# A change to a kernel

A Trainium2 kernel in raw Bass for eight cores. Each change is traced through the code before it is run; then its result is given, and at the end why.

## The inputs

From the reference program:

~~~python
kernel_name = 'mk_seq_preln_d1_jaxref_2048_7141a3'
~~~

The reference program's inputs, by name, type and shape, before any split over the cores:

~~~text
L0_attn_x: float32 [1, 16384, 2048]
L0_attn_W: float32 [2048, 2048]
L0_attn_lam_logit: float32 [4]
L0_attn_eta: float32 [4]
L0_attn_gamma: float32 [2048]
L0_attn_beta: float32 [2048]
L0_ffn_SU_ug: float32 [2048]
L0_ffn_SU_dp: float32 [8192]
L0_ffn_Wscale_ug: float32 [16384]
L0_ffn_Wscale_dp: float32 [2048]
L0_ffn_W_up: float32 [8192, 2048]
L0_ffn_W_gate: float32 [8192, 2048]
L0_ffn_W_down: float32 [2048, 8192]
~~~

## The kernel

This version passes the check below. Parts that the changes do not touch are left out, as marked.

~~~python
import numpy as np
import contextlib
import concourse.bass as bass
import concourse.mybir as mybir
from concourse.bass_utils import run_bass_kernel_spmd
F32 = mybir.dt.float32
BF16 = mybir.dt.bfloat16
AF = mybir.ActivationFunctionType
ALU = mybir.AluOpType
NCORE = 8
T = 2048
D = 2048
J = 8192
TC = T // 128
DC = D // 128
JC = J // 128
PREV = (NCORE - 1) * TC
NX = PREV + TC
NB = D // 64
NS = 4 * JC
EPS = 1e-5
# ... lines 22 to 28 stand in the diff
        tiles.append(("O", j))
# ... lines 30 to 32 left out
OWN_AT = [n for n, (kind, _) in enumerate(XTILES) if kind == "O"]
# ... lines 34 to 42 stand in the diff
    xown = nc.dram_tensor("xown", [T, D], F32, kind="ExternalInput")
    wzT = nc.dram_tensor("wzT", [D, D], F32, kind="ExternalInput")
    wug = nc.dram_tensor("wug", [2 * JC, 128, DC * 128], F32, kind="ExternalInput")
    wdn = nc.dram_tensor("wdn", [NB, 128, JC * 64], F32, kind="ExternalInput")
# ... lines 47 to 50 left out
    gammain = nc.dram_tensor("gammain", [1, D], F32, kind="ExternalInput")
    betain = nc.dram_tensor("betain", [1, D], F32, kind="ExternalInput")
# ... lines 53 to 55 left out
    v_dram = nc.dram_tensor("v_dram", [4, 128, JC, 512], BF16, kind="Internal")
    wdh_dram = nc.dram_tensor("wdh_dram", [NB, 128, JC, 64], BF16, kind="Internal")
    top = contextlib.ExitStack()
    def sem(name):
        return top.enter_context(nc.semaphore(name))
    def sb(name, shape, dt=F32):
        return top.enter_context(nc.sbuf_tensor(name, shape, dt))
    def ps(stack, name, shape, dt=F32):
        return stack.enter_context(nc.psum_tensor(name, shape, dt))
# ... lines 65 to 67 left out
    s_p = [sem(f"s_p{i}") for i in range(RING)]
    s_o = [sem("s_o0"), sem("s_o1")]
# ... lines 70 to 79 stand in the diff
    s_x2 = [sem(f"s_x2{i}") for i in range(8)]
    s_y = [sem(f"s_y{i}") for i in range(8)]
    pe_x = sem("pe_x")
    pe_xt = sem("pe_xt")
    pe_z = sem("pe_z")
    pe_cl = sem("pe_cl")
    pe_h = sem("pe_h")
    pe_ut = sem("pe_ut")
    pe_uh = sem("pe_uh")
    pe_gate = sem("pe_gate")
    pe_up = sem("pe_up")
# ... lines 91 to 99 left out
    dv_clm = sem("dv_clm")
    dv_hbn = sem("dv_hbn")
    dv_hmv = sem("dv_hmv")
    dv_hg = sem("dv_hg")
    dv_x2 = sem("dv_x2")
    dv_ut = sem("dv_ut")
    dv_uh = sem("dv_uh")
    dv_bu = sem("dv_bu")
    dv_v = sem("dv_v")
# ... lines 109 to 115 left out
    ac_ex = sem("ac_ex")
# ... lines 117 to 128 stand in the diff
    gp_rs = sem("gp_rs")
    gp_w4 = sem("gp_w4")
    gp_xb = sem("gp_xb")
# ... lines 132 to 134 left out
    h128_s = cpc_s[:, 0:128]
    i128b_s = cpc_s[:, 128:256]
    lnl = sb("lnl", [128, 5])
    nhalf = sb("nhalf", [128, 2])
# ... lines 139 to 146 stand in the diff
    mv = sb("mv", [128, 2 * NX])
    rs = sb("rs", [128, 4])
    rso = sb("rso", [128, TC])
    veps = sb("veps", [128, 2])
    bst = [sb(f"bst{i}", [128, 24]) for i in range(3)]
    vscT = sb("vscT", [128, JC])
# ... lines 153 to 161 stand in the diff
    xb = at("xb", [128, D], BF16, 124 * K)
    z = [at(f"z{j}", [128, D], BF16, (128 + 4 * j) * K) for j in range(TC)]
# ... lines 164 to 174 left out
    dec = [at(f"dec{k}", [128, 128], F32, (148 + k) * K) for k in range(4)]
    cpa_s = at("cpa_s", [128, 10 + PREV], F32, 152 * K)
# ... lines 177 to 218 stand in the diff
        col = 64 + 16 * ("sum", "ssq", "m2", "sqm", "var", "veps", "hrs", "xrs", "nb").index(name) + j
        return mv[:, col:col + 1]
    def wr_mov(i, k):
        return wr[i][:, :].rearrange("p (b c d) -> p b c d", b=8, c=4)[:, :, k, :]
    def wh_product(n, part):
# ... lines 224 to 232 stand in the diff
            pe.wait_ge(s_p[i % RING], 16 * (i // RING + 1))
# ... lines 234 to 237 left out
            pe.matmul(pp[:, 64:68], ones[:, :], w8b[i % 8][:, 4:8],
                      start=False, stop=(i == PREV - 1)).then_inc(pe_x, 1)
        def own_transposes(j, half):
            pe.wait_ge(ac_xb, j + 1)
            if 2 * j + half:
                pe.wait_ge(ac_xt, 2 * j + half)
            for c in range(8 * half, 8 * half + 8):
                ins = pe.transpose(pt[:, (c % 8) * 128:(c % 8 + 1) * 128],
                                   xb[:, c * 128:(c + 1) * 128], i128b_s)
            ins.then_inc(pe_xt, 1)
# ... lines 248 to 290 left out
        for s in range(4):
            for c in range(DC):
                ins = pe.matmul(pcl[s][0:68, :], pppad[:, c * 68:(c + 1) * 68],
# ... lines 294 to 346 stand in the diff
                return
# ... lines 348 to 350 left out
                pe.wait_ge(ac_wh, m - 1)
# ... lines 352 to 393 stand in the diff
                if dq == 0 and quad % 2 == 0:
                    pe.wait_ge(s_vp[quad // 2], 16 * (tb + 1))
                pe.wait_ge(s_wr[n % 8], 16 * (n // 8 + 1))
                for k in range(4):
                    c = quad * 4 + k
                    for t in range(4):
                        ins = pe.matmul(pd[grp % 2][t][:, :],
                                        vb[tb % 2][:, c * 512 + t * 128:c * 512 + (t + 1) * 128],
                                        wr_mov(n % 8, k), start=(c == 0), stop=(c == JC - 1))
                ins.then_inc(pe_q, 1)
    def dve_program(dv):
        steps = [0]
        def step(ins):
            steps[0] += 1
            ins.then_inc(dv_step, 1)
# ... lines 409 to 449 left out
        for n, (kind, i) in enumerate(XTILES):
# ... lines 451 to 460 left out
            ins.then_inc(dv_bn, 1)
# ... lines 462 to 466 left out
        dv.wait_ge(pe_x, PREV)
        dv.tensor_copy(csum[:, :], pp[:, 64:68]).then_inc(dv_cs, 1)
        dv.wait_ge(dv_cs, 1)
        dv.tensor_sub(pppad[:, :].rearrange("p (c m) -> p c m", m=68)[:, :, 64:68],
                      pp[:, 0:64].rearrange("p (c k) -> p c k", k=4),
                      csum[:, :].rearrange("p (o k) -> p o k", o=1).broadcast_to([128, DC, 4])
                      ).then_inc(dv_pp, 1)
# ... lines 474 to 521 stand in the diff
        def wh_op(b, k):
            lvl, sub = k // 2, k % 2
            src = (win, wbp, wbq, wbp, wbq, wbp)[lvl]
            dst = (wbp, wbq, wbp, wbq, wbp, wbf[b % 2])[lvl]
            lo, hi = halves(src, 1 << lvl)
            out = halves(dst, 1 << lvl)[sub]
            if sub == 0:
                if lvl == 0:
                    dv.wait_ge(s_wdn, 16 * (b + 1))
                if lvl == 5 and b >= 2:
                    dv.wait_ge(pe_wh, 8 * (b - 1))
                if b or lvl:
                    dv.wait_ge(dv_bf, 12 * b + 2 * lvl)
                dv.tensor_add(out, lo, hi).then_inc(dv_bf, 1)
            elif lvl == 0:
                dv.tensor_sub(out, lo, hi).then_inc(dv_raw, 1)
                dv.wait_ge(dv_raw, b + 1)
                dv.sem_inc(dv_bf, 1)
            elif lvl == 5:
                dv.tensor_sub(out, lo, hi).then_inc(dv_wh, 1)
                dv.wait_ge(dv_wh, b + 1)
                dv.sem_inc(dv_bf, 1)
# ... lines 544 to 577 stand in the diff
                for k in ((0,), (1,), (2, 3, 4), (5, 6, 7), (8, 9, 10, 11))[m % 5]:
                    wh_op(m // 5, k)
        dv.wait_ge(s_wsd, 16)
        for grp in range(16):
            dq = grp % 4
            dv.wait_ge(pe_q, 16 * (grp + 1))
            for t in range(4):
# ... lines 585 to 587 left out
                dv.tensor_mul(ye[t][:, :], pd[grp % 2][t][:, :],
                              wsd_b[:, dq * 512:(dq + 1) * 512]).then_inc(dv_t, 1)
# ... lines 590 to 594 left out
    def act_program(ac):
        ac.dma_start(out=cpa_s[:, :], in_=cpain[:, :]).then_inc(s_lam, 16)
        ac.dma_start(out=cpc_s[:, :], in_=cpcin[:, :]).then_inc(s_const, 16)
        ac.dma_start(out=cpb_s[:, :], in_=cpbin[:, :]).then_inc(s_const, 16)
        ac.dma_start(out=ex_s[:, :], in_=exin[:, :]).then_inc(s_const, 16)
# ... lines 600 to 629 left out
        def own_z(j, q):
# ... lines 631 to 635 left out
            ac.activation(z[j][:, q * 512:(q + 1) * 512], pz[m % 2][:, :], AF.Identity,
                          scale=rso[:, j:j + 1]).then_inc(ac_z, 1)
        for j in range(TC):
# ... lines 639 to 644 left out
                own_z(j - 1, 3)
# ... lines 646 to 686 stand in the diff
            if m is None:
                return
            b, i = m // 8, m % 8
            ac.wait_ge(pe_wh, m + 1)
            if b >= 2 and i == 0:
# ... lines 692 to 729 stand in the diff
            if n >= 8:
                ac.wait_ge(s_y[n % 8], 16 * (n // 8))
# ... lines 732 to 738 stand in the diff
            tb, dq, t = n // 16, n // 4 % 4, n % 4
            r = (tb * 4 + t) * 128
            ac.wait_ge(dv_y, n + 1)
            ac.dma_start(out=yout[r:r + 128, dq * 512:(dq + 1) * 512],
                         in_=xe[n % 8][:, :]).then_inc(s_y[n % 8], 16)
# ... lines 744 to 747 left out
        for i in range(8):
# ... lines 749 to 786 stand in the diff
                         ).then_inc(s_vp[p], 16)
        def load_wr(n):
            dq, quad = n // 16 % 4, n % 16
# ... lines 790 to 830 stand in the diff
            tb, q = n // 64, n % 64
            sy.wait_ge(pe_q, n - 7)
            load_wr(n)
            if tb < 3 and q >= 16 and q % 4 == 0 and q < 48:
                if tb and q == 16:
                    sy.wait_ge(pe_q, 64 * tb)
                load_v(tb + 1, (q - 16) // 4)
    def pool_program(gp):
        steps = [0]
        def step(ins):
            steps[0] += 1
            ins.then_inc(gp_step, 1)
# ... lines 843 to 863 left out
        for p in range(NX // 2):
# ... lines 865 to 871 left out
            for n in (2 * p, 2 * p + 1):
                if XTILES[n][0] == "O":
                    j = XTILES[n][1]
                    gp.tensor_scalar(rso[:, j:j + 1], r[:, n % 2:n % 2 + 1], -1.0, 1.0, ALU.mult,
                                     ALU.mult).then_inc(gp_rs, 1)
# ... lines 877 to 880 left out
                if i >= 8:
                    gp.wait_ge(pe_x, i - 7)
# ... lines 883 to 885 left out
                gp.tensor_scalar(w8b[i % 8][:, 4:8], w8b[i % 8][:, 0:4], mv[:, 2 * n:2 * n + 1],
                                 1.0, ALU.mult, ALU.mult).then_inc(gp_w4, 1)
                if i >= 3 and i + RING - 3 < PREV:
# ... lines 889 to 907 stand in the diff
            wait_step()
            step(gp.tensor_tensor(stat("sqm", j), stat("m2", j), stat("m2", j), ALU.mult))
# ... lines 910 to 912 left out
            step(gp.tensor_tensor(stat("xrs", j), stat("var", j), nhalf[:, 0:1], ALU.pow))
# ... lines 914 to 926 stand in the diff
                gp.wait_ge(ac_wh, 8 * (b + 1))
                gp.dma_start(out=wdh_dram[b, :, :, :].rearrange("q c d -> q (c d)"),
# ... lines 929 to 936 stand in the diff
# ... lines 937 to 969 left out
    wug = np.ascontiguousarray(np.stack([by_j(W_up), by_j(W_gate)], axis=1)
                               ).reshape(2 * JC, 128, DC * 128)
    wdn = np.ascontiguousarray(W_down.reshape(NB, 64, JC, 128).transpose(0, 3, 2, 1)
                               ).reshape(NB, 128, JC * 64)
# ... lines 974 to 1013 left out
~~~

## The check

Each version is built for the chip and then run in the instruction-level simulator with its race detector on. The run must end, and the outputs must be finite and agree with the reference within bounds. A version can fail by a data race, a semaphore race, a deadlock, NaN or inf, wrong values, a read of memory that it has not written, or a refusal by the build. The simulator fills memory that was never written with NaN and refuses most reads of bytes that still belong to an earlier tile.

## Change 1, to the kernel above

~~~diff
--- before.py
+++ after.py
@@ -22,7 +22,7 @@
 SCALE = 64.0
 RING = 11
 FAR = 5.0e5
-WH0 = 8
+WH0 = 32
 def tile_order():
     tiles = []
     for j in range(TC):
@@ -34,9 +34,37 @@
 PREV_AT = [n for n, (kind, _) in enumerate(XTILES) if kind == "P"]
 PERIOD = 7
 Z_BY = [0, 0, 10, 20, 30, 40, 50, 58]
-SLOTS = [(0, 0), (0, 1), (1, 0), (1, 1), (0, 2), (1, 2), (0, 3), (1, 3)]
-SLOTS += [(jc, g) for jc in range(2, JC) for g in range(4)]
-LAST_SLOT = [max(n for n, s in enumerate(SLOTS) if s[0] == jc) for jc in range(JC)]
+def slot_order():
+    slots, visit_of = [], []
+    visits = []
+    def block(jcs, groups):
+        first = len(visits)
+        visits.extend(jcs)
+        for g in groups:
+            for i, jc in enumerate(jcs):
+                slots.append((jc, g))
+                visit_of.append(first + i)
+    for jc in range(8):
+        block([jc], [0])
+    block([8, 9, 10, 11], [0, 1])
+    block([12, 13, 14, 15], [0, 1, 2])
+    block([0, 1], [1, 2, 3])
+    for jc in range(2, 8):
+        block([jc], [1, 2, 3])
+    for jc in range(8, 12):
+        block([jc], [2, 3])
+        block([jc + 4], [3])
+    for jc in range(16, JC):
+        block([jc], [0, 1, 2, 3])
+    return slots, visit_of, visits
+SLOTS, VISIT_OF, VISITS = slot_order()
+LAST_SLOT = [max(n for n, v in enumerate(VISIT_OF) if v == w) for w in range(len(VISITS))]
+SLOT_OF = {s: n for n, s in enumerate(SLOTS)}
+H_AT = {7: 7, 8: 13, 9: 19, 10: 26, 11: 40, 12: 44, 13: 57, 14: 63, 15: 70}
+T_AT = {1: 23, 2: 61, 3: 99}
+U_AT = {1: 31, 2: 69, 3: 107}
+SQ_AT = {5: 6, 6: 12, 7: 19, 8: 25, 9: 30, 10: 37, 11: 56, 12: 70, 13: 73, 14: 77, 15: 94}
+XH_AT = {5: 9, 6: 15, 7: 21, 8: 28, 9: 33, 10: 40, 11: 59, 12: 72, 13: 75, 14: 79, 15: 97}
 def build_nc():
     nc = bass.Bass("TRN2", target_bir_lowering=False)
     xfull = nc.dram_tensor("xfull", [PREV * 128, D], F32, kind="ExternalInput")
@@ -70,10 +98,10 @@
     s_gb = sem("s_gb")
     s_x = [sem(f"s_x{i}") for i in range(3)]
     s_x2st = [sem(f"s_x2st{i}") for i in range(3)]
-    s_wst = [sem(f"s_wst{i}") for i in range(3)]
+    s_wc = [sem(f"s_wc{i}") for i in range(4)]
     s_wdn = sem("s_wdn")
     s_wdh = [sem("s_wdh0"), sem("s_wdh1")]
-    s_vst = [sem("s_vst0"), sem("s_vst1")]
+    s_vst = [sem(f"s_vst{i}") for i in range(4)]
     s_vp = [sem(f"s_vp{i}") for i in range(8)]
     s_wr = [sem(f"s_wr{i}") for i in range(8)]
     s_wsd = sem("s_wsd")
@@ -117,12 +145,12 @@
     ac_xb = sem("ac_xb")
     ac_xt = sem("ac_xt")
     ac_z = sem("ac_z")
+    ac_h = sem("ac_h")
     ac_sq = sem("ac_sq")
     ac_xh = sem("ac_xh")
     ac_ut = sem("ac_ut")
     ac_uh = sem("ac_uh")
     ac_sil = sem("ac_sil")
-    ac_wc = sem("ac_wc")
     ac_wh = sem("ac_wh")
     gp_lam = sem("gp_lam")
     gp_step = sem("gp_step")
@@ -139,8 +167,6 @@
     bmat = sb("bmat", [128, 128], BF16)
     amat = sb("amat", [68, T], BF16)
     clpad = sb("clpad", [128, 132], BF16)
-    pppad = sb("pppad", [128, DC * 68], BF16)
-    ew = sb("ew", [128, 4 * PREV])
     ones = sb("ones", [128, 128], BF16)
     csum = sb("csum", [128, 4])
     w8b = [sb(f"w8b{i}", [128, 8], BF16) for i in range(8)]
@@ -153,9 +179,12 @@
     wsgT = sb("wsgT", [128, JC])
     suT = sb("suT", [128, DC])
     K = 1024
-    arena = nc.sbuf_base
+    arena = nc.sbuf_base + 4096
     def at(name, shape, dt, off):
         return nc.alloc_sbuf_tensor_at(name, shape, dt, offset=arena + off)
+    ew = at("ew", [128, 4 * PREV], F32, -4096)
+    pppad = at("pppad", [128, DC * 68], BF16, -4096 + 16 * PREV)
+    silb = [at(f"silb{i}", [128, 512], F32, -4096 + 2048 * i) for i in range(2)]
     wz = at("wz", [128, DC * D], BF16, 0)
     ring = [at(f"ring{i}", [128, D], BF16, (64 + 4 * i) * K) for i in range(RING)]
     xo = [at(f"xo{i}", [128, D], F32, (108 + 8 * i) * K) for i in range(2)]
@@ -177,42 +206,54 @@
     lam_s = cpa_s[:, 0:10]
     expo_s = cpa_s[:, 10:10 + PREV]
     uT_s = at("uT_s", [128, DC * T], BF16, 0)
-    hg = at("hg", [128, D], F32, 64 * K)
-    xt = [at(f"xt{i}", [128, D], F32, (72 + 8 * i) * K) for i in range(3)]
+    xt3 = [at("xt0", [128, D], F32, 72 * K), at("xt1", [128, D], F32, 64 * K),
+           at("xt2", [128, D], F32, 48 * K)]
+    xt14 = at("xt14", [128, D], F32, 168 * K)
+    hs = [at(f"hs{i}", [128, D], F32, (80 + 8 * i) * K) for i in range(2)]
     xh = [at(f"xh{i}", [128, D], BF16, (96 + 4 * i) * K) for i in range(4)]
     gam_b = at("gam_b", [128, D], F32, 112 * K)
     bet_b = at("bet_b", [128, D], F32, 120 * K)
-    ubf = at("ubf", [128, DC * 512], BF16, 128 * K)
     clm = at("clm", [68, D], BF16, 192 * K)
+    ubf3 = at("ubf3", [128, DC * 512], BF16, 176 * K)
     win = at("win", [128, JC * 64], F32, 64 * K)
     wbp = at("wbp", [128, JC * 64], BF16, 80 * K)
     wbq = at("wbq", [128, JC * 64], BF16, 88 * K)
     wbf = [at(f"wbf{i}", [128, JC * 64], BF16, (96 + 8 * i) * K) for i in range(2)]
     who = [at(f"who{i}", [128, JC * 64], BF16, (112 + 8 * i) * K) for i in range(2)]
-    wst = [at(f"wst{i}", [128, DC * 128], F32, (144 + 8 * i) * K) for i in range(3)]
-    wcb = [at(f"wcb{i}", [128, DC * 128], BF16, (168 + 4 * i) * K) for i in range(4)]
-    vch = [at(f"vch{i}", [128, T], BF16, (184 + 4 * i) * K) for i in range(2)]
-    silb = [at(f"silb{i}", [128, 512], F32, (192 + 2 * i) * K) for i in range(2)]
+    wcb = [at(f"wcb{i}", [128, 2 * DC * 128], BF16, (128 + 8 * i) * K) for i in range(4)]
+    wcb_3 = at("wcb_3", [128, 2 * DC * 128], BF16, 56 * K)
+    vch = [at(f"vch{i}", [128, 512], BF16, (160 + i) * K) for i in range(4)]
+    vch_0 = [at(f"vch_0{i}", [128, 512], BF16, (32 + i) * K) for i in range(4)]
     vb = [at(f"vb{i}", [128, JC * 512], BF16, (64 - 64 * i) * K) for i in range(2)]
-    wr = [at(f"wr{i}", [128, 8 * 4 * 64], BF16, (128 + 4 * i) * K) for i in range(8)]
-    xe = [at(f"xe{i}", [128, 512], F32, (160 + 2 * i) * K) for i in range(8)]
-    ye = [at(f"ye{i}", [128, 512], F32, (176 + 2 * i) * K) for i in range(4)]
-    wsd_b = at("wsd_b", [128, D], F32, 184 * K)
+    wr = [at(f"wr{i}", [128, 8 * 4 * 64], BF16, (164 + 4 * i) * K) for i in range(8)]
+    xe = [at(f"xe{i}", [128, 512], F32, (128 + 2 * i) * K) for i in range(8)]
+    ye = [at(f"ye{i}", [128, 512], F32, (144 + 2 * i) * K) for i in range(4)]
+    wsd_b = at("wsd_b", [128, D], F32, 152 * K)
     with contextlib.ExitStack() as st:
         pp = ps(st, "pp", [128, 512])
         pt = ps(st, "pt", [128, 1024], BF16)
         pz = [ps(st, f"pz{i}", [128, 512]) for i in range(2)]
-        pcl = [ps(st, f"pcl{i}", [128, 512]) for i in range(4)]
+        pcl_b = [ps(st, f"pcl{i}", [128, 512]) for i in range(4)]
+    pcl = [pcl_b[2], pcl_b[3], pcl_b[0], pcl_b[1]]
     with contextlib.ExitStack() as st:
-        put = [ps(st, f"put{i}", [128, 1024], BF16) for i in range(2)]
-        ph = [ps(st, f"ph{i}", [128, 1024]) for i in range(3)]
+        put = [ps(st, f"put{i}", [128, 1024], BF16) for i in range(8)]
     with contextlib.ExitStack() as st:
         bank = [ps(st, f"bank{i}", [128, 512]) for i in range(8)]
-    puh = [bank[0], bank[1]]
+    pg = [bank[2], bank[4]]
+    pu = [bank[3], bank[5]]
+    ph = [bank[6], bank[7]]
     pw = [bank[0], bank[1]]
-    pg = [bank[6], bank[2], bank[4]]
-    pu = [bank[7], bank[3], bank[5]]
-    pd = [[bank[0], bank[1], bank[2], bank[3]], [bank[4], bank[5], bank[6], bank[7]]]
+    pd = [[bank[0], bank[1], bank[6], bank[7]], [bank[2], bank[3], bank[4], bank[5]]]
+    def u_bank(g, i):
+        return (0, 1, 6, 7)[i % 4] if g == 0 else i % 2
+    def u_of(g, c):
+        return uT_s[:, (16 * g + c) * 512:(16 * g + c + 1) * 512]
+    def xt(j):
+        return xt14 if j == 14 else xt3[j % 3]
+    def wcb_of(v):
+        return wcb_3 if v == 3 else wcb[v % 4]
+    def vch_of(n):
+        return vch_0[n] if n < 4 else vch[n % 4]
     def hmv(j):
         return mv[:, 2 * j:2 * j + 2]
     def stat(name, j):
@@ -224,9 +265,9 @@
         b, k = (n - 7 - WH0) // 5, (n - 7 - WH0) % 5
         return 8 * b + 2 * k + part if 0 <= b < NB and k < 4 else None
     def ut_done(g, p):
-        return (16 * g + 2 * p + 2, 0) if g < 3 else (48 + 2 * (p // 2 + 1), 2 * ((p + 1) // 2))
+        return (16 * g + 2 * p - 6, 8) if g else (2 * (p // 2 + 1), 2 * ((p + 1) // 2))
     def uh_done(g, c):
-        return (16 * g + c + 1, 0) if g < 3 else (48 + c // 2 + 1, (c + 1) // 2)
+        return (16 * g + c - 7, 8) if g else (c // 2 + 1, (c + 1) // 2)
     def pe_program(pe):
         def prev_sums(n):
             i = XTILES[n][1]
@@ -294,53 +335,58 @@
                                 wz[:, c * D + s * 512:c * D + (s + 1) * 512], start=False,
                                 stop=(c == DC - 1))
             ins.then_inc(pe_cl, 1)
-        def h_half(n):
-            j, hh = n // 2, n % 2
-            if n < 2:
-                pe.wait_ge(dv_clm, 2 * hh + 2)
-            if n == 1 or n == 2:
-                pe.wait_ge(dv_clm, 4)
-            if n >= 3:
-                pe.wait_ge(dv_hg, n - 2)
-            for s in range(2):
-                e = slice(hh * 1024 + s * 512, hh * 1024 + (s + 1) * 512)
-                q = slice(s * 512, (s + 1) * 512)
-                pe.matmul(ph[n % 3][:, q], bmat[:, :], z[j][:, e], start=True, stop=False)
-                ins = pe.matmul(ph[n % 3][:, q], amat[:, j * 128:(j + 1) * 128], clm[:, e],
-                                start=False, stop=True)
-            ins.then_inc(pe_h, 1)
-        def u_evacuated(done, sems):
-            for want, s in zip(done, sems):
+        def h_part(j, q):
+            m = 4 * j + q
+            if j == 0:
+                pe.wait_ge(dv_clm, q + 1)
+            if m >= 2:
+                pe.wait_ge(ac_h, m - 1)
+            if j == 5 and q < 2:
+                u_evacuated(uh_done(0, DC - 1))
+            e = slice(q * 512, (q + 1) * 512)
+            pe.matmul(ph[m % 2][:, :], bmat[:, :], z[j][:, e], start=True, stop=False)
+            pe.matmul(ph[m % 2][:, :], amat[:, j * 128:(j + 1) * 128], clm[:, e],
+                      start=False, stop=True).then_inc(pe_h, 1)
+        def u_evacuated(done):
+            for want, sm in zip(done, (ac_ut, dv_ut)):
                 if want:
-                    pe.wait_ge(s, want)
+                    pe.wait_ge(sm, want)
+        def uh_evacuated(done):
+            for want, sm in zip(done, (ac_uh, dv_uh)):
+                if want:
+                    pe.wait_ge(sm, want)
         def u_transposes(g, p):
             pe.wait_ge(ac_xh, 4 * g + 4)
-            if p >= 2:
-                u_evacuated(ut_done(g, p - 2), (ac_ut, dv_ut))
-            elif g:
-                u_evacuated(uh_done(g - 1, DC - 2 + p), (ac_uh, dv_uh))
+            if g == 0 and p in (2, 3):
+                pe.wait_ge(ac_h, 20)
+            if g and p < 2:
+                uh_evacuated(uh_done(g - 1, DC - 2 + p))
+            back = 2 if g else 4
+            if p >= back:
+                u_evacuated(ut_done(g, p - back))
             for c in (2 * p, 2 * p + 1):
                 for t in range(4):
                     q = (c % 2) * 512 + t * 128
-                    ins = pe.transpose(put[p % 2][:, q:q + 128], xh[t][:, c * 128:(c + 1) * 128],
-                                       i128b_s)
+                    ins = pe.transpose(put[u_bank(g, p)][:, q:q + 128],
+                                       xh[t][:, c * 128:(c + 1) * 128], i128b_s)
             ins.then_inc(pe_ut, 1)
         def u_hadamard(g, c):
-            u_evacuated(ut_done(g, max(c // 2, 6 + c if c < 2 else 0)), (ac_ut, dv_ut))
-            if c >= 2:
-                u_evacuated(uh_done(g, c - 2), (ac_uh, dv_uh))
-            u0 = c * T + g * 512
-            pe.matmul(puh[c % 2][:, :], h128_s, uT_s[:, u0:u0 + 512],
+            back = 2 if g else 4
+            u_evacuated(ut_done(g, max(c // 2, 8 - back + c if c < back else 0)))
+            if c >= back:
+                uh_evacuated(uh_done(g, c - back))
+            pe.matmul(bank[u_bank(g, c)][:, :], h128_s, u_of(g, c),
                       start=True, stop=True).then_inc(pe_uh, 1)
-        for n in range(2 * TC):
-            h_half(n)
-            g = (n - 12) // 8
-            if n % 8 == 4 and n >= 12:
-                for p in range(8):
-                    u_transposes(g, p)
-            if n % 8 == 6 and n >= 14:
-                for c in range(DC):
-                    u_hadamard((n - 14) // 8, c)
+        for j in range(5):
+            for q in range(4):
+                h_part(j, q)
+        for p in range(8):
+            u_transposes(0, p)
+        for c in range(DC):
+            u_hadamard(0, c)
+        for j in (5, 6):
+            for q in range(4):
+                h_part(j, q)
         def wh_matmul(n, part):
             m = wh_product(n, part)
             if m is None:
@@ -352,42 +398,42 @@
             pe.matmul(pw[part][:, :], h128_s, wbf[b % 2][:, i * 512:(i + 1) * 512],
                       start=True, stop=True).then_inc(pe_wh, 1)
         def beside(n, quarter):
-            if n == 2:
-                u_transposes(3, 2 * quarter)
-                u_transposes(3, 2 * quarter + 1)
-            elif n == 3:
-                for c in range(4 * quarter, 4 * quarter + 4):
-                    u_hadamard(3, c)
-            elif quarter % 2:
+            k = 4 * n + quarter
+            for j, first in H_AT.items():
+                if first <= k < first + 4:
+                    h_part(j, k - first)
+            for g in (1, 2, 3):
+                if T_AT[g] <= k < T_AT[g] + 8:
+                    u_transposes(g, k - T_AT[g])
+                if U_AT[g] <= k < U_AT[g] + 8:
+                    u_hadamard(g, 2 * (k - U_AT[g]))
+                    u_hadamard(g, 2 * (k - U_AT[g]) + 1)
+            if quarter % 2:
                 wh_matmul(n, quarter // 2)
-        def ug_products(out, w, g, n, part, done):
+        def ug_products(out, w, i, g, n, part, done):
             for c in range(DC):
-                ins = pe.matmul(out[:, :], wcb[w][:, c * 128:(c + 1) * 128],
-                                uT_s[:, c * T + g * 512:c * T + (g + 1) * 512],
-                                start=(c == 0), stop=(c == DC - 1))
+                ins = pe.matmul(out[:, :], w[:, (16 * i + c) * 128:(16 * i + c + 1) * 128],
+                                u_of(g, c), start=(c == 0), stop=(c == DC - 1))
                 if c == 7:
                     beside(n, 2 * part)
             ins.then_inc(done, 1)
             beside(n, 2 * part + 1)
         for n, (jc, g) in enumerate(SLOTS):
-            r, w = n % 3, 2 * (jc % 2)
-            pe.wait_ge(ac_wc, 4 * jc + 4)
-            if n < 8:
-                pe.wait_ge(dv_bu, 8 * (g + 1))
-            if n < 3:
-                pe.wait_ge(dv_hg, 30 + n)
-            else:
-                pe.wait_ge(dv_v, n - 2)
-            ug_products(pg[r], w + 1, g, n, 0, pe_gate)
-            ug_products(pu[r], w, g, n, 1, pe_up)
+            v = VISIT_OF[n]
+            pe.wait_ge(s_wc[v % 4], 32 * (v // 4 + 1))
+            pe.wait_ge(dv_bu, 8 * (g + 1))
+            if n >= 2:
+                pe.wait_ge(ac_sil, n - 1)
+            ug_products(pg[n % 2], wcb_of(v), 1, g, n, 0, pe_gate)
+            if n >= 2:
+                pe.wait_ge(dv_v, n - 1)
+            ug_products(pu[n % 2], wcb_of(v), 0, g, n, 1, pe_up)
         pe.wait_ge(ac_wh, 8 * NB)
         for grp in range(16):
             tb, dq = grp // 4, grp % 4
-            if grp == 0:
-                pe.wait_ge(dv_v, NS - 2)
-            elif grp == 1:
+            if grp == 1:
                 pe.wait_ge(dv_v, NS)
-            else:
+            elif grp:
                 pe.wait_ge(dv_t, 4 * (grp - 1))
             for quad in range(16):
                 n = grp * 16 + quad
@@ -474,48 +520,59 @@
         for s in range(4):
             dv.wait_ge(pe_cl, s + 1)
             dv.tensor_copy(clm[:, s * 512:(s + 1) * 512], pcl[s][0:68, :]).then_inc(dv_clm, 1)
-        def u_butterfly(g, k):
-            lvl, sub = k // 2, k % 2
-            own = uT_s[:, :].rearrange("p (c t) -> p c t", t=T)[:, :, g * 512:(g + 1) * 512]
-            tmp = ubf[:, :].rearrange("p (c t) -> p c t", t=512)
-            src, dst = (own, tmp) if lvl % 2 == 0 else (tmp, own)
-            d = 1 << lvl
-            lo, hi = [src.rearrange("p (a two d) t -> p a two d t", two=2, d=d)[:, :, i, :, :]
-                      for i in range(2)]
-            out = dst.rearrange("p (a two d) t -> p a two d t", two=2, d=d)[:, :, sub, :, :]
-            if k == 0:
-                for want, s in zip(uh_done(g, DC - 1), (ac_uh, dv_uh)):
-                    if want:
-                        dv.wait_ge(s, want)
-            if sub == 0 and (g or k):
-                dv.wait_ge(dv_bu, 8 * g + k)
-            (dv.tensor_sub if sub else dv.tensor_add)(out, lo, hi).then_inc(dv_bu, 1)
-        for j in range(TC):
-            for hh in range(2):
-                dv.wait_ge(pe_h, 2 * j + hh + 1)
-                for s in range(2):
-                    i = 2 * hh + s
-                    ins = dv.bn_stats(bst[j % 2][:, 6 * i:6 * i + 6],
-                                      ph[(2 * j + hh) % 3][:, s * 512:(s + 1) * 512])
+        def u_butterfly(g, first, last):
+            own = uT_s[:, g * 8192:(g + 1) * 8192].rearrange("p (c t) -> p c t", t=512)
+            other = uT_s[:, (g + 1) * 8192:(g + 2) * 8192] if g < 3 else ubf3[:, :]
+            tmp = other.rearrange("p (c t) -> p c t", t=512)
+            for k in range(first, last):
+                lvl, sub = k // 2, k % 2
+                src, dst = (own, tmp) if lvl % 2 == 0 else (tmp, own)
+                d = 1 << lvl
+                lo, hi = [src.rearrange("p (a two d) t -> p a two d t", two=2, d=d)[:, :, i, :, :]
+                          for i in range(2)]
+                out = dst.rearrange("p (a two d) t -> p a two d t", two=2, d=d)[:, :, sub, :, :]
+                if k == 0:
+                    for want, sm in zip(uh_done(g, DC - 1), (ac_uh, dv_uh)):
+                        dv.wait_ge(sm, want)
+                    if g == 1:
+                        for i in range(4):
+                            dv.wait_ge(s_vst[i], 16)
+                    if g == 2:
+                        dv.wait_ge(s_x2st[2], 16 * 4)
+                if sub == 0 and (g or k):
+                    dv.wait_ge(dv_bu, 8 * g + k)
+                (dv.tensor_sub if sub else dv.tensor_add)(out, lo, hi).then_inc(dv_bu, 1)
+        def h_sums(j):
+            for q in range(4):
+                dv.wait_ge(ac_h, 4 * j + q + 1)
+                ins = dv.bn_stats(bst[j % 2][:, 6 * q:6 * q + 6],
+                                  hs[j % 2][:, q * 512:(q + 1) * 512])
             ins.then_inc(dv_hbn, 1)
             dv.wait_ge(dv_hbn, j + 1)
             dv.bn_aggr(hmv(j), bst[j % 2][:, :]).then_inc(dv_hmv, 1)
+        def x2_of(j):
             if j == 0:
                 dv.wait_ge(s_gb, 32)
             dv.wait_ge(dv_hmv, j + 1)
-            for hh in range(2):
-                half = slice(hh * 1024, (hh + 1) * 1024)
-                dv.scalar_tensor_tensor(hg[:, half], ph[(2 * j + hh) % 3][:, :], hmv(j)[:, 0:1],
-                                        gam_b[:, half], ALU.subtract, ALU.mult).then_inc(dv_hg, 1)
+            dv.scalar_tensor_tensor(hs[j % 2][:, :], hs[j % 2][:, :], hmv(j)[:, 0:1],
+                                    gam_b[:, :], ALU.subtract, ALU.mult).then_inc(dv_hg, 1)
             dv.wait_ge(gp_hrs, j + 1)
             dv.wait_ge(gp_xb, j + 1)
-            dv.wait_ge(dv_hg, 2 * j + 2)
-            dv.scalar_tensor_tensor(xt[j % 3][:, :], hg[:, :], stat("hrs", j), xt[j % 3][:, :],
+            dv.wait_ge(dv_hg, j + 1)
+            dv.scalar_tensor_tensor(xt(j)[:, :], hs[j % 2][:, :], stat("hrs", j), xt(j)[:, :],
                                     ALU.mult, ALU.add, accum_out=stat("sum", j)).then_inc(dv_x2, 1)
-            g, part = (j - 6) // 4, (j - 6) % 4
-            if g >= 0 and part < 2:
-                for k in range(4 * part, 4 * part + 4):
-                    u_butterfly(g, k)
+        for j in range(5):
+            h_sums(j)
+            x2_of(j)
+        for p in range(1, 8, 2):
+            dv.wait_ge(pe_ut, p + 1)
+            for c in (2 * p, 2 * p + 1):
+                dv.tensor_scalar(u_of(0, c), put[u_bank(0, p)][:, (c % 2) * 512:(c % 2 + 1) * 512],
+                                 suT[:, c:c + 1], None, ALU.mult).then_inc(dv_ut, 1)
+        for c in range(1, DC, 2):
+            dv.wait_ge(pe_uh, c + 1)
+            dv.tensor_copy(u_of(0, c), bank[u_bank(0, c)][:, :]).then_inc(dv_uh, 1)
+        u_butterfly(0, 0, 8)
         def halves(buf, dist):
             vv = buf[:, :].rearrange("p (g two q) -> p g two q", two=2, q=dist * 64)
             return vv[:, :, 0, :], vv[:, :, 1, :]
@@ -544,34 +601,73 @@
             else:
                 dv.tensor_sub(out, lo, hi).then_inc(dv_bf, 1)
         def v_of(n):
-            jc, g = SLOTS[n]
-            r = n % 3
+            jc, r = SLOTS[n][0], n % 2
             dv.wait_ge(ac_sil, n + 1)
             dv.wait_ge(pe_up, n + 1)
-            if jc >= 2 and g == 0:
-                dv.wait_ge(s_vst[jc % 2], 16 * (jc // 2))
-            dv.scalar_tensor_tensor(vch[jc % 2][:, g * 512:(g + 1) * 512], pu[r][:, :],
-                                    vscT[:, jc:jc + 1], silb[n % 2][:, :],
-                                    ALU.mult, ALU.mult).then_inc(dv_v, 1)
-        for n in range(2):
+            if n == 4:
+                dv.wait_ge(pe_h, 36)
+            if n >= 8:
+                dv.wait_ge(s_vst[n % 4], 16 * (n // 4))
+            dv.scalar_tensor_tensor(vch_of(n)[:, :], pu[r][:, :], vscT[:, jc:jc + 1],
+                                    silb[n % 2][:, :], ALU.mult, ALU.mult).then_inc(dv_v, 1)
+        h_sums(5)
+        x2_of(5)
+        v_of(0)
+        h_sums(6)
+        x2_of(6)
+        v_of(1)
+        h_sums(7)
+        v_of(2)
+        x2_of(7)
+        v_of(3)
+        h_sums(8)
+        v_of(4)
+        x2_of(8)
+        v_of(5)
+        h_sums(9)
+        x2_of(9)
+        v_of(6)
+        h_sums(10)
+        v_of(7)
+        x2_of(10)
+        v_of(8)
+        u_butterfly(1, 0, 2)
+        v_of(9)
+        u_butterfly(1, 2, 5)
+        v_of(10)
+        u_butterfly(1, 5, 8)
+        v_of(11)
+        h_sums(11)
+        v_of(12)
+        x2_of(11)
+        v_of(13)
+        h_sums(12)
+        x2_of(12)
+        v_of(14)
+        h_sums(13)
+        v_of(15)
+        x2_of(13)
+        v_of(16)
+        h_sums(14)
+        x2_of(14)
+        v_of(17)
+        v_of(18)
+        u_butterfly(2, 0, 3)
+        v_of(19)
+        u_butterfly(2, 3, 5)
+        v_of(20)
+        u_butterfly(2, 5, 8)
+        v_of(21)
+        h_sums(15)
+        x2_of(15)
+        for n in range(22, 28):
             v_of(n)
-        for p in range(1, 8, 2):
-            dv.wait_ge(pe_ut, 24 + p + 1)
-            for c in (2 * p, 2 * p + 1):
-                dv.tensor_scalar(uT_s[:, c * T + 1536:c * T + 2048],
-                                 put[1][:, (c % 2) * 512:(c % 2 + 1) * 512],
-                                 suT[:, c:c + 1], None, ALU.mult).then_inc(dv_ut, 1)
-        v_of(2)
-        for c in range(1, DC, 2):
-            dv.wait_ge(pe_uh, 48 + c + 1)
-            dv.tensor_copy(uT_s[:, c * T + 1536:c * T + 2048], puh[1][:, :]).then_inc(dv_uh, 1)
-        v_of(3)
-        for k in range(4):
-            u_butterfly(3, k)
-        v_of(4)
-        for k in range(4, 8):
-            u_butterfly(3, k)
-        for n in range(5, NS):
+        u_butterfly(3, 0, 3)
+        v_of(28)
+        u_butterfly(3, 3, 5)
+        v_of(29)
+        u_butterfly(3, 5, 8)
+        for n in range(30, NS):
             v_of(n)
             m = n - WH0
             if 0 <= m // 5 < NB:
@@ -646,41 +742,38 @@
             for q in range(3):
                 own_z(j, q)
         own_z(TC - 1, 3)
+        def h_out(j, q):
+            ac.wait_ge(pe_h, 4 * j + q + 1)
+            if j >= 2:
+                ac.wait_ge(dv_x2, j - 1)
+            ac.copy(hs[j % 2][:, q * 512:(q + 1) * 512],
+                    ph[(4 * j + q) % 2][:, :]).then_inc(ac_h, 1)
         def u_turned(g, p):
             ac.wait_ge(pe_ut, 8 * g + p + 1)
+            if g:
+                ac.wait_ge(dv_bu, 8 * g)
             for c in (2 * p, 2 * p + 1):
-                ac.activation(uT_s[:, c * T + g * 512:c * T + (g + 1) * 512],
-                              put[p % 2][:, (c % 2) * 512:(c % 2 + 1) * 512], AF.Identity,
-                              scale=suT[:, c:c + 1]).then_inc(ac_ut, 1)
+                ac.activation(u_of(g, c), put[u_bank(g, p)][:, (c % 2) * 512:(c % 2 + 1) * 512],
+                              AF.Identity, scale=suT[:, c:c + 1]).then_inc(ac_ut, 1)
         def u_out(g, c):
             ac.wait_ge(pe_uh, 16 * g + c + 1)
-            ac.copy(uT_s[:, c * T + g * 512:c * T + (g + 1) * 512],
-                    puh[c % 2][:, :]).then_inc(ac_uh, 1)
+            ac.copy(u_of(g, c), bank[u_bank(g, c)][:, :]).then_inc(ac_uh, 1)
         def square(j):
             ac.wait_ge(dv_x2, j + 1)
-            ac.activation(z[j][:, :], xt[j % 3][:, :], AF.Square,
+            if j >= 4:
+                ac.wait_ge(pe_ut, 8 * (j // 4))
+            ac.activation(xh[j % 4][:, :], xt(j)[:, :], AF.Square,
                           accum_out=stat("ssq", j)).then_inc(ac_sq, 1)
         def normalize(j):
             ac.wait_ge(gp_nb, j + 1)
-            ac.activation(xh[j % 4][:, :], xt[j % 3][:, :], AF.Identity, bias=stat("nb", j),
+            ac.activation(xh[j % 4][:, :], xt(j)[:, :], AF.Identity, bias=stat("nb", j),
                           scale=stat("xrs", j)).then_inc(ac_xh, 1)
-        def cast(jc, part):
-            i, h = 2 * jc + part // 2, part % 2
-            ac.wait_ge(s_wst[i % 3], 16 * (i // 3 + 1))
-            if jc < 2:
-                ac.wait_ge(pe_h, 28)
-            else:
-                ac.wait_ge(pe_up, LAST_SLOT[jc - 2] + 1)
-            ac.copy(wcb[i % 4][:, h * 1024:(h + 1) * 1024],
-                    wst[i % 3][:, h * 1024:(h + 1) * 1024]).then_inc(ac_wc, 1)
         def silu(n):
             ac.wait_ge(pe_gate, n + 1)
-            if n < 2:
-                ac.wait_ge(pe_h, 2 * TC)
-            else:
+            if n >= 2:
                 ac.wait_ge(dv_v, n - 1)
             jc = SLOTS[n][0]
-            ac.activation(silb[n % 2][:, :], pg[n % 3][:, :], AF.Silu,
+            ac.activation(silb[n % 2][:, :], pg[n % 2][:, :], AF.Silu,
                           scale=wsgT[:, jc:jc + 1]).then_inc(ac_sil, 1)
         def wh_out(n, part):
             m = wh_product(n, part)
@@ -692,38 +785,54 @@
                 ac.wait_ge(s_wdh[b % 2], 16 * (b // 2))
             ac.mul(who[b % 2][:, i * 512:(i + 1) * 512], pw[part][:, :],
                    1.0 / float(np.sqrt(J))).then_inc(ac_wh, 1)
-        for j in range(TC):
-            square(j)
-            if j >= 4 and j % 4 == 0:
-                for p in range(8):
-                    u_turned(j // 4 - 1, p)
-            if j >= 5 and j % 4 == 1:
-                for c in range(DC):
-                    u_out(j // 4 - 1, c)
-            if j == TC - 2:
-                for part in range(4):
-                    cast(0, part)
-            if j == TC - 1:
-                silu(0)
-                for part in range(4):
-                    cast(1, part)
-            normalize(j)
-        silu(1)
+        def h_chunk(j):
+            for q in range(4):
+                h_out(j, q)
+        h_chunk(0)
+        h_chunk(1)
+        square(0)
+        h_chunk(2)
+        normalize(0)
+        square(1)
+        h_chunk(3)
+        normalize(1)
+        square(2)
+        h_chunk(4)
+        normalize(2)
+        square(3)
+        normalize(3)
         for p in range(0, 8, 2):
-            u_turned(3, p)
-        silu(2)
+            u_turned(0, p)
         for c in range(0, DC, 2):
-            u_out(3, c)
-        for n in range(3, NS):
-            jc, g = SLOTS[n]
+            u_out(0, c)
+        square(4)
+        h_chunk(5)
+        normalize(4)
+        h_chunk(6)
+        def beside(n, quarter):
+            k = 4 * n + quarter
+            for j, first in H_AT.items():
+                if first <= k < first + 4:
+                    h_out(j, k - first)
+            for g in (1, 2, 3):
+                if T_AT[g] <= k < T_AT[g] + 8:
+                    u_turned(g, k - T_AT[g])
+                if U_AT[g] <= k < U_AT[g] + 8:
+                    u_out(g, 2 * (k - U_AT[g]))
+                    u_out(g, 2 * (k - U_AT[g]) + 1)
+            if quarter % 2:
+                wh_out(n, quarter // 2)
+            for j, at_k in SQ_AT.items():
+                if at_k == k:
+                    square(j)
+            for j, at_k in XH_AT.items():
+                if at_k == k:
+                    normalize(j)
+        for n in range(NS):
+            beside(n, 0)
             silu(n)
-            wh_out(n, 0)
-            if n in (6, 7):
-                cast(2, 2 * (n - 6))
-                cast(2, 2 * (n - 6) + 1)
-            elif n >= 8 and jc + 1 < JC:
-                cast(jc + 1, g)
-            wh_out(n, 1)
+            for quarter in (1, 2, 3):
+                beside(n, quarter)
         def load_x2(n):
             tb, dq, t = n // 16, n // 4 % 4, n % 4
             r = (tb * 4 + t) * 128
@@ -732,7 +841,6 @@
             ac.dma_start(out=xe[n % 8][:, :],
                          in_=x2_dram[r:r + 128, dq * 512:(dq + 1) * 512]).then_inc(s_x2[n % 8], 16)
         ac.wait_ge(pe_up, NS)
-        ac.wait_ge(ac_wc, NS)
         for n in range(8):
             load_x2(n)
         for n in range(64):
@@ -749,38 +857,28 @@
             ac.wait_ge(s_y[i], 16 * 8)
     def sp_program(sy):
         for j in range(TC):
-            if j:
-                sy.wait_ge(ac_xb, j)
+            if j >= 2:
+                sy.wait_ge(ac_xb, j - 1)
             sy.dma_start(out=xo[j % 2][:, :],
                          in_=xown[j * 128:(j + 1) * 128, :]).then_inc(s_o[j % 2], 16)
         def load_x(j):
-            sy.dma_start(out=xt[j % 3][:, :],
+            sy.dma_start(out=xt(j)[:, :],
                          in_=xown[j * 128:(j + 1) * 128, :]).then_inc(s_x[j % 3], 16)
-        def load_w(i):
-            if i >= 3:
-                sy.wait_ge(ac_wc, 2 * (i - 2))
-            sy.dma_start(out=wst[i % 3][:, :], in_=wug[i, :, :]).then_inc(s_wst[i % 3], 16)
-        last = PREV - 1
-        sy.wait_ge(s_p[last % RING], 16 * (last // RING + 1))
-        sy.wait_ge(pe_x, PREV - 2)
-        sy.wait_ge(pe_xt, 2 * TC)
-        load_x(0)
-        sy.dma_start(out=gam_b[:, :], in_=gammain[0:1, :].broadcast_to([128, D])).then_inc(s_gb, 16)
-        sy.dma_start(out=bet_b[:, :], in_=betain[0:1, :].broadcast_to([128, D])).then_inc(s_gb, 16)
-        load_x(1)
-        load_x(2)
-        for j in range(TC):
+        def store_x2(j):
             sy.wait_ge(dv_x2, j + 1)
             sy.dma_start(out=x2_dram[j * 128:(j + 1) * 128, :],
-                         in_=xt[j % 3][:, :]).then_inc(s_x2st[j % 3], 16)
-            if j + 3 < TC:
-                sy.wait_ge(s_x2st[j % 3], 16 * (j // 3 + 1))
-                sy.wait_ge(ac_xh, j + 1)
-                load_x(j + 3)
-            if j == TC - 4:
-                sy.wait_ge(pe_h, 20)
-                for i in range(3):
-                    load_w(i)
+                         in_=xt(j)[:, :]).then_inc(s_x2st[j % 3], 16)
+        def reload_x(j):
+            sy.wait_ge(s_x2st[j % 3], 16 * (j // 3))
+            sy.wait_ge(ac_xh, j - 2)
+            load_x(j)
+        def store_v(n):
+            jc, g = SLOTS[n]
+            sy.wait_ge(dv_v, n + 1)
+            sy.dma_start(out=v_dram[g, :, jc, :], in_=vch_of(n)[:, :]).then_inc(s_vst[n % 4], 16)
+        def stored_v(n):
+            for i in range(4):
+                sy.wait_ge(s_vst[i], 16 * ((n - i) // 4 + 1))
         def load_v(tb, p):
             sy.dma_start(out=vb[tb % 2][:, p * 4096:(p + 1) * 4096],
                          in_=v_dram[tb, :, p * 8:(p + 1) * 8, :].rearrange("q c t -> q (c t)")
@@ -790,41 +888,76 @@
             sy.dma_start(out=wr[n % 8][:, :].rearrange("q (b k) -> q b k", b=8),
                          in_=wdh_dram[dq * 8:(dq + 1) * 8, :, quad * 4:(quad + 1) * 4, :]
                          .rearrange("b q c d -> q b (c d)")).then_inc(s_wr[n % 8], 16)
-        load_w(3)
-        for i in range(3):
-            sy.wait_ge(s_x2st[i], 16 * (6 if i == 0 else 5))
-        sy.wait_ge(ac_xh, TC)
-        sy.dma_start(out=win[:, :], in_=wdn[0, :, :]).then_inc(s_wdn, 16)
-        for n in range(NS):
-            if n >= 2 and n % 2 == 0 and n // 2 + 3 < 2 * JC:
-                load_w(n // 2 + 3)
+        last = PREV - 1
+        sy.wait_ge(s_p[last % RING], 16 * (last // RING + 1))
+        sy.wait_ge(pe_x, PREV - 2)
+        sy.wait_ge(pe_xt, 2 * TC)
+        load_x(0)
+        sy.dma_start(out=gam_b[:, :], in_=gammain[0:1, :].broadcast_to([128, D])).then_inc(s_gb, 16)
+        sy.dma_start(out=bet_b[:, :], in_=betain[0:1, :].broadcast_to([128, D])).then_inc(s_gb, 16)
+        sy.wait_ge(pe_x, PREV)
+        load_x(1)
+        sy.wait_ge(pe_cl, 4)
+        load_x(2)
+        for j in range(6):
+            store_x2(j)
+            reload_x(j + 3)
+        store_v(0)
+        store_x2(6)
+        store_v(1)
+        reload_x(9)
+        store_v(2)
+        store_x2(7)
+        store_v(3)
+        reload_x(10)
+        store_v(4)
+        store_x2(8)
+        store_v(5)
+        reload_x(11)
+        store_x2(9)
+        store_v(6)
+        reload_x(12)
+        store_v(7)
+        store_x2(10)
+        store_v(8)
+        reload_x(13)
+        sy.wait_ge(pe_h, 48)
+        load_x(14)
+        for n in range(9, 14):
+            store_v(n)
+        store_x2(11)
+        store_v(14)
+        store_x2(12)
+        store_v(15)
+        store_x2(13)
+        store_v(16)
+        reload_x(15)
+        store_x2(14)
+        for n in range(17, 22):
+            store_v(n)
+        store_x2(15)
+        for n in range(22, NS):
+            store_v(n)
+            if n == 27:
+                sy.wait_ge(s_x2st[0], 16 * 6)
+                sy.wait_ge(s_x2st[1], 16 * 5)
+                sy.wait_ge(ac_xh, TC)
+                sy.dma_start(out=win[:, :], in_=wdn[0, :, :]).then_inc(s_wdn, 16)
             m = n - WH0
             if m >= 0 and m % 5 == 2 and m // 5 + 1 < NB:
                 sy.wait_ge(dv_raw, m // 5 + 1)
                 sy.dma_start(out=win[:, :], in_=wdn[m // 5 + 1, :, :]).then_inc(s_wdn, 16)
-            if n == 182:
+            if n == 202:
                 sy.wait_ge(s_wdh[0], 16 * NB // 2)
                 sy.wait_ge(s_wdh[1], 16 * NB // 2)
-                for m in range(4):
-                    load_wr(m)
-            if n >= 184 and n % 8 == 0:
-                p = (n - 184) // 8
-                if p < 5:
-                    sy.wait_ge(s_vst[0], 16 * 20)
-                    sy.wait_ge(s_vst[1], 16 * 20)
-                    load_v(0, p)
-            if n == 208 or n == 240:
-                p = 5 if n == 208 else 6
-                sy.wait_ge(s_vst[0], 16 * 4 * (p + 1))
-                sy.wait_ge(s_vst[1], 16 * 4 * (p + 1))
+                for i in range(8):
+                    load_wr(i)
+            if 206 <= n <= 230 and n % 4 == 2:
+                p = (n - 206) // 4
+                stored_v(SLOT_OF[(8 * p + 7, 0)])
                 load_v(0, p)
-        sy.wait_ge(ac_wc, NS)
-        for m in range(4, 8):
-            load_wr(m)
-        sy.wait_ge(s_vst[0], 16 * 32)
-        sy.wait_ge(s_vst[1], 16 * 32)
+        stored_v(NS - 1)
         load_v(0, 7)
-        sy.wait_ge(dv_v, NS)
         sy.wait_ge(ac_sil, NS)
         sy.dma_start(out=wsd_b[:, :], in_=wsdpin[0:1, :].broadcast_to([128, D])).then_inc(s_wsd, 16)
         for n in range(8, 256):
@@ -889,19 +1022,14 @@
                     load_prev(i + RING - 3)
         def add_beta(j):
             gp.wait_ge(s_x[j % 3], 16 * (j // 3 + 1))
-            gp.tensor_tensor(xt[j % 3][:, :], xt[j % 3][:, :], bet_b[:, :],
-                             ALU.add).then_inc(gp_xb, 1)
-        gp.wait_ge(s_gb, 32)
-        add_beta(0)
-        add_beta(1)
-        for j in range(TC):
+            gp.tensor_tensor(xt(j)[:, :], xt(j)[:, :], bet_b[:, :], ALU.add).then_inc(gp_xb, 1)
+        def h_deviation(j):
             gp.wait_ge(dv_hmv, j + 1)
             step(gp.tensor_scalar(stat("veps", j), hmv(j)[:, 1:2], EPS, 1.0, ALU.add, ALU.mult))
             wait_step()
             gp.tensor_tensor(stat("hrs", j), stat("veps", j), nhalf[:, 0:1],
                              ALU.pow).then_inc(gp_hrs, 1)
-            if j + 2 < TC:
-                add_beta(j + 2)
+        def x2_deviation(j):
             gp.wait_ge(ac_sq, j + 1)
             step(gp.tensor_scalar(stat("m2", j), stat("sum", j), 1.0 / D, 1.0, ALU.mult, ALU.mult))
             step(gp.tensor_scalar(stat("var", j), stat("ssq", j), 1.0 / D, EPS, ALU.mult, ALU.add))
@@ -914,13 +1042,81 @@
             wait_step()
             gp.tensor_scalar(stat("nb", j), stat("m2", j), stat("xrs", j), -1.0, ALU.mult,
                              ALU.mult).then_inc(gp_nb, 1)
+        def load_w(v):
+            if v == 0 or v == 1:
+                gp.wait_ge(pe_h, 8 * v + 8)
+            elif v == 2:
+                gp.wait_ge(pe_h, 24)
+            elif v == 3:
+                gp.wait_ge(pe_cl, 4)
+            else:
+                gp.wait_ge(pe_up, LAST_SLOT[v - 4] + 1)
+            if v == 7:
+                gp.wait_ge(pe_h, 32)
+            for i in range(2):
+                gp.dma_start(out=wcb_of(v)[:, i * 2048:(i + 1) * 2048],
+                             in_=wug[2 * VISITS[v] + i, :, :]).then_inc(s_wc[v % 4], 16)
+        gp.wait_ge(s_gb, 32)
+        add_beta(0)
+        for j in range(4):
+            h_deviation(j)
+            add_beta(j + 1)
+            x2_deviation(j)
+        load_w(0)
+        load_w(1)
+        load_w(3)
+        h_deviation(4)
+        add_beta(5)
+        x2_deviation(4)
+        load_w(2)
+        h_deviation(5)
+        add_beta(6)
+        load_w(4)
+        x2_deviation(5)
+        h_deviation(6)
+        add_beta(7)
+        load_w(5)
+        x2_deviation(6)
+        h_deviation(7)
+        add_beta(8)
+        load_w(6)
+        x2_deviation(7)
+        h_deviation(8)
+        add_beta(9)
+        load_w(7)
+        load_w(8)
+        x2_deviation(8)
+        h_deviation(9)
+        add_beta(10)
+        load_w(9)
+        x2_deviation(9)
+        h_deviation(10)
+        load_w(10)
+        load_w(11)
+        x2_deviation(10)
+        add_beta(11)
+        h_deviation(11)
+        load_w(12)
+        add_beta(12)
+        load_w(13)
+        x2_deviation(11)
+        h_deviation(12)
+        add_beta(13)
+        load_w(14)
+        h_deviation(13)
+        add_beta(14)
+        load_w(15)
+        h_deviation(14)
+        x2_deviation(12)
+        x2_deviation(13)
+        x2_deviation(14)
+        add_beta(15)
+        h_deviation(15)
+        x2_deviation(15)
         for n in range(NS):
-            jc, g = SLOTS[n]
-            if n == LAST_SLOT[jc]:
-                gp.wait_ge(dv_v, n + 1)
-                gp.dma_start(out=v_dram[:, :, jc, :].rearrange("b q t -> q b t"),
-                             in_=vch[jc % 2][:, :].rearrange("q (b t) -> q b t", b=4)
-                             ).then_inc(s_vst[jc % 2], 16)
+            v = VISIT_OF[n] + 4
+            if n == LAST_SLOT[VISIT_OF[n]] and 16 <= v < len(VISITS):
+                load_w(v)
             m = n - 11 - WH0
             if m >= 0 and m % 5 == 0 and m // 5 < NB:
                 b = m // 5
@@ -929,8 +1125,8 @@
                              in_=who[b % 2][:, :]).then_inc(s_wdh[b % 2], 16)
         gp.wait_ge(s_wdh[0], 16 * NB // 2)
         gp.wait_ge(s_wdh[1], 16 * NB // 2)
-        gp.wait_ge(s_vst[0], 16 * 32)
-        gp.wait_ge(s_vst[1], 16 * 32)
+        for i in range(4):
+            gp.wait_ge(s_vst[i], 16 * NS // 4)
     blk = top.enter_context(nc.Block())
     blk.tensor(pe_program)
     blk.vector(dve_program)
~~~

### Trace

1. The diff in order.
   - `WH0` goes 8→32. `slot_order` builds SLOTS, VISIT_OF and VISITS, and the `*_AT` tables are added.
   - Semaphores: `s_wst`→`s_wc[4]`, `s_vst` becomes 4, `ac_h` is new, `ac_wc` is removed.
   - SBUF: `ew`, `pppad` and `silb` go into a 4096-byte strip. `xt3`, `xt14`, `hs`, `ubf3`, `wcb`, `wcb_3`, `vch`, `vch_0`, `wr`, `xe`, `ye` and `wsd_b` get new offsets.
   - PSUM: `put` covers 8 banks, pg/pu use 2-5, `ph` 6-7, `pw` 0-1; `u_bank` is new.
   - PE: `h_part`, `u_evacuated`, `uh_evacuated`, new `beside`, new slot waits.
   - DVE: `h_sums`, `x2_of`, `u_butterfly`, a hand-laid v_of order.
   - ACT: `h_out`, `square` into `xh`, `beside`.
   - SP: `store_v` per slot, reloads, late loads.
   - Pool: casting `load_w`, split deviations, a hand-laid order.

2. Slots. Blocks give n=0..7 (jc 0-7, g0), 8..15 (jc 8-11, g0-1), 16..27 (jc 12-15, g0-2), 28..33 (jc 0-1, g1-3), 34..51, 52..63, then 48×4 up to 255. That is 256 = NS. Visits: 8+4+4+2+6+8+48 = 80. Every (jc, g) appears once.

3. Strip: `ew` takes 4·112·4 = 1792 bytes and `pppad` 16·68·2 = 2176, together 3968 of 4096. `silb` fills 4096. Arena top stays at 196 K (`wr[7]`). Net growth is 4096−3968 = 128 bytes; the other fixed tensors are partly left out, so no total can be formed.

4. Weights. `load_w` casts fp32 to bf16 on Pool's queue; the Trainium skill allows a cast only on that software path, so the operand is legal. Two DMAs add 32 per visit, and PE waits `32 * (v // 4 + 1)`. Can visit v+4 fill that wait early? It waits on `pe_up` of visit v, so no. `wcb[0]` at 128-136 K covers z0,z1 and waits `pe_h` 8; `wcb[1]` 16; `wcb[2]` 24; `wcb[3]` (z6,z7) 32. `wcb_3` at 56-64 K waits `pe_cl` 4 for the end of `wz`.

5. Other reused bytes. `vch` at 160-164 K is z8, and `if n == 4: dv.wait_ge(pe_h, 36)` closes it. `xt14` at 168 K is z10,z11, closed by `sy.wait_ge(pe_h, 48)`. Butterfly 1 uses group 2 (32-48 K) as scratch; the waits `s_vst[i]` ≥ 16 cover `vch_0`. Butterfly 2 uses group 3; `s_x2st[2]` ≥ 64 covers stores 2, 5, 8, 11 of `xt2`, and `normalize(11)` lies behind group 2's transposes through `ac_xh` 12. Those close.

6. Late loads. The last wh step lies below n=192, products below n=199, and Pool's last `wdh` store is at n=198. SP waits for both `s_wdh` at n=202 and begins `vb[0]` at n=206. Closed.

7. PSUM sharing before the slot loop. Group 0 uses `u_bank` (0,1,6,7), and `ph` is banks 6,7. Entering: for p=2,3, `pe.wait_ge(ac_h, 20)` drains chunks 0..4 from banks 6,7. Closed on that side.

8. Leaving group 0: is bank 6 drained before `h_part(5, 0)` writes it? u_hadamard(0,14) writes `bank[u_bank(0,14)]`; 14%4 = 2, so bank 6. ACT empties it with `ac.copy(u_of(g, c), bank[u_bank(g, c)][:, :]).then_inc(ac_uh, 1)`. u_hadamard(0,15) writes bank 7, emptied by DVE with `.then_inc(dv_uh, 1)`.

9. PE then runs `h_part(5,0)`: m=20, so `ph[0]` = bank 6. Its waits are `ac_h` ≥ 19, already met since step 7, and `u_evacuated(uh_done(0, DC - 1))`. `uh_done(0,15)` = (8, 8). `u_evacuated` pairs these with `(ac_ut, dv_ut)`, the transposes' counters. Both reached 8 before the hadamards finished: u_hadamard(0,3) already asked for `ut_done(0, 7)` = (8, 8). So the wait passes at once. The helper naming `ac_uh`/`dv_uh` is `uh_evacuated`, and it is not called here.

10. Does another wait order it? u_hadamard(0,15) waits `uh_done(0, 11)` = (6, 6), that is, copies up to c=10 by ACT and c=11 by DVE. Copy c=14 would be `ac_uh` 8. No wait of PE between u_hadamard(0,14) and `h_part(5,0)` reaches 8. So PE may write bank 6 while ACT still reads the hadamard result, and c=12 may itself still be waiting on ACT. `h_part(5,1)` does the same to bank 7 against DVE's copy of c=15; it waits `ac_h` ≥ 20, again already true. The Trainium skill's PSUM page says a TensorE write and a ScalarE or VectorE read of one bank and quadrant are not arbitrated and raise a collision.

11. ACT against PE in the slot loop. `square(j)` now writes `xh[j % 4]` and waits `pe_ut` ≥ 8·(j//4). `SQ_AT[8]` = 25 wants `pe_ut` 16, all of group 1's transposes, k=23..30. PE at k=28 (p=5) wants `ut_done(1, 3)` = (16, 8), whose `ac_ut` 16 comes from `u_turned(1,3)`, at k=26 on ACT. ACT stands at k=25 behind the square; `pe_ut` stops at 13. Neither moves: a cycle, on every schedule that gets there.

12. Remaining places, briefly. pg/pu rotate over two sets, with `ac_sil` and `dv_v` n−1 freeing them. `pd` set 0 reuses banks 0,1,6,7, free by the last `ac_wh` and the h copies; set 1 waits `dv_v` NS at grp 1. `wsd_b` follows `stored_v(NS - 1)`, hence `pe_up` NS.

13. Ranking. The cycle of step 11 lies at slot 6-7. The unordered bank writes of step 9 come earlier, before slot 0, and no schedule orders them; with PE going straight from c=15 into `h_part(5,0)`, ACT's copy of c=14 is likely still pending. The forecast is a data race on PSUM banks 6 and 7, PE writing against the copies out, with the deadlock as what would follow if it went unreported.

Verdict before the run: it fails with a data race (chance of passing: 2 in 100).

### Result

The version failed with a data race.

~~~text
PsumBankConflict: PSUM bank conflict (core 0): PE WRITE(bank6) and the earlier Activation READ(bank6) both use PSUM bank 6, partitions 0-31, and nothing orders them: the earlier instruction is Activation instruction #175 and engine PE is only synchronized with Activation instructions through #173.
Prior Instruction I-23104 : ACT TensorCopy out=[dt.bfloat16@uT_s_89_set+7168:[[32768, 128], [1, 512]]] in=[dt.float32@bank6_set:[[512, 128], [1, 512]]]  update:S[ac_uh]++1
Current Instruction I-4128 :  PE Matmult out=[dt.float32@bank6_set:[[512, 128], [1, 512]]] in=[dt.bfloat16@z5_67_set:[[2048, 128], [1, 512]], dt.bfloat16@bmat_set:[[128, 128], [1, 128]]] start_tensor_calc=True stop_tensor_calc=False tile_size=(128, 128) tile_position=(0, 0) 
~~~

## Trying a fix

Steps 9 and 10 found it: I-4128 is `h_part(5, 0)` writing bank6, and I-23104, Activation #175, is the copy of c=14. The guard must count `ac_uh`/`dv_uh`. Step 11's cycle is mended too, and four DMA waits on `s_vst`, `s_x` and `s_x2st` are raised or added.

~~~diff
--- before.py
+++ after.py
@@ -64,5 +64,5 @@
 T_AT = {1: 23, 2: 61, 3: 99}
 U_AT = {1: 31, 2: 69, 3: 107}
-SQ_AT = {5: 6, 6: 12, 7: 19, 8: 25, 9: 30, 10: 37, 11: 56, 12: 70, 13: 73, 14: 77, 15: 94}
+SQ_AT = {5: 6, 6: 12, 7: 19, 8: 28, 9: 30, 10: 37, 11: 56, 12: 70, 13: 73, 14: 77, 15: 94}
 XH_AT = {5: 9, 6: 15, 7: 21, 8: 28, 9: 33, 10: 40, 11: 59, 12: 72, 13: 75, 14: 79, 15: 97}
 def build_nc():
@@ -343,5 +343,5 @@
                 pe.wait_ge(ac_h, m - 1)
             if j == 5 and q < 2:
-                u_evacuated(uh_done(0, DC - 1))
+                uh_evacuated(uh_done(0, DC - 1))
             e = slice(q * 512, (q + 1) * 512)
             pe.matmul(ph[m % 2][:, :], bmat[:, :], z[j][:, e], start=True, stop=False)
@@ -537,5 +537,5 @@
                     if g == 1:
                         for i in range(4):
-                            dv.wait_ge(s_vst[i], 16)
+                            dv.wait_ge(s_vst[i], 32)
                     if g == 2:
                         dv.wait_ge(s_x2st[2], 16 * 4)
@@ -923,4 +923,5 @@
         reload_x(13)
         sy.wait_ge(pe_h, 48)
+        sy.wait_ge(s_x[2], 16 * 4)
         load_x(14)
         for n in range(9, 14):
@@ -933,4 +934,5 @@
         store_v(16)
         reload_x(15)
+        sy.wait_ge(s_x2st[2], 16 * 4)
         store_x2(14)
         for n in range(17, 22):
@@ -942,4 +944,5 @@
                 sy.wait_ge(s_x2st[0], 16 * 6)
                 sy.wait_ge(s_x2st[1], 16 * 5)
+                sy.wait_ge(s_x2st[2], 16 * 5)
                 sy.wait_ge(ac_xh, TC)
                 sy.dma_start(out=win[:, :], in_=wdn[0, :, :]).then_inc(s_wdn, 16)
~~~

`ac_uh` and `dv_uh` 8 cover copies c=14 and c=15. At k=28 `u_turned(1, 5)` precedes `square(8)`, so `ac_ut` reaches 20 and PE can finish group 1. Stores 0 to 7, load 11 and stores 11 and 14 are now counted before later increments or reuse; each awaited DMA is already issued. Residual risk: the many hand-laid orders beyond these points, another cycle or race among them, and the unprinted SBUF total. Chance of passing: 66 in 100.

The patched version passed the check.

The run confirms the patch as a whole, in simulation and not on a chip. It cures the bank race, and `square(8)` at k=28 removes step 11's cycle. The four DMA hunks were not tested alone, so no run shows their need. "Each awaited DMA is already issued" is false for `s_vst`: `store_v(7)` sits behind `reload_x(12)` on SP, so DVE may arrive earlier.

## Why change 1 failed

`u_evacuated` compares its pair with `ac_ut`/`dv_ut`, while `uh_done` counts `ac_uh`/`dv_uh`. A wait orders a bank's next writer only if its count cannot be reached before the copies out of that bank have finished. In the first kernel `u_evacuated` took its semaphores as an argument, and `ph` was a separate allocation beside `put`, not a view of `bank`.

The rule is on the Trainium skill's PSUM page: two engines on one bank and quadrant must be ordered. On a chip an overlap raises `PSUM_COLLISION` with mostly wrong reads, and an early `start=True` write destroys the product (not run).

The trace in hindsight. The forecast was right. Steps 8 to 10 decided it, and the message bears out their arithmetic for bank 6. Step 10's bank 7 pair, DVE's copy of c=15 against `h_part(5,1)`, is not in the message, but the same repaired wait orders it.

Step 11's cycle is there by the code: `square(8)` at k=25 needs `pe_ut` 16, and PE stops at 13 at k=28. The step missed that `beside` runs `h_part(10,2)` ahead of p=5 there, so PE stops first on `ac_h` 41, due from `h_out(10,0)` at k=26 on ACT. The need of p=5 for `ac_ut` 16, from `u_turned(1,3)` also at k=26, stands behind it. The failing run stopped before reaching it. In the patched version `SQ_AT[8]` is 28: `h_out(10,0)` and `u_turned(1,5)` then come before the square on ACT, so PE can issue group 1's last transposes at k=30.

To carry over. When a change splits one wait helper into two with fixed semaphores, check at each call that the count comes from the counters the helper names, especially where a PSUM bank passes to a new writer. When work is placed by a slot table, check that each wait's target can be reached without work that the waiting engine does only later.
